# A change to a kernel

A Trainium2 kernel in raw Bass. Each change is traced through the code before it is run; then its result is given, and at the end why.

## The inputs

The reference program's inputs, by name, type and shape:

~~~text
L0_attn_x: float32 [8, 512, 128]
L0_attn_Wq: float32 [128, 128]
L0_attn_bq: float32 [128]
L0_attn_Wk: float32 [128, 128]
L0_attn_bk: float32 [128]
L0_attn_Wv: float32 [128, 128]
L0_attn_bv: float32 [128]
L0_attn_Wo: float32 [128, 128]
L0_attn_bo: float32 [128]
L0_ffn_conv_w: float32 [128, 128, 3]
L0_ffn_conv_b: float32 [128]
L0_ffn_wqkv: float32 [384, 128]
L0_ffn_bqkv: float32 [384]
L0_ffn_wo: float32 [128, 128]
L0_ffn_bo: float32 [128]
L0_ffn_ln1_g: float32 [128]
L0_ffn_ln1_b: float32 [128]
L0_ffn_gate_w: float32 [128, 8]
L0_ffn_gate_b: float32 [8]
L0_ffn_w1: float32 [8, 128, 512]
L0_ffn_b1: float32 [8, 512]
L0_ffn_w2: float32 [8, 512, 128]
L0_ffn_b2: float32 [8, 128]
L0_ffn_ln2_g: float32 [128]
L0_ffn_ln2_b: float32 [128]
~~~

## The kernel

This version passes the check below. Parts that the changes do not touch are left out, as marked.

~~~python
from contextlib import ExitStack
import numpy as np
import concourse.bass as bass
from concourse import mybir
ALU = mybir.AluOpType
ACT = mybir.ActivationFunctionType
AX = mybir.AxisListType
F32 = mybir.dt.float32
F32R = mybir.dt.float32r
BF16 = mybir.dt.bfloat16
B, S, D = 8, 512, 128
H, DH = 16, 8
E, FF = 8, 512
TC = S // 128
FC = FF // 128
G, HG = 4, 4
SEG, DIL = 64, 4
EPS = 1e-5
SCALE = float(DH) ** -0.5
UNITS = 2 * B
PART_OF_ROW = ((0, 0, 0, 1, 1, 2), (0, 1, 2, 0, 1, 0))
# ... lines 22 to 33 stand in the diff
class Unit:
    def __init__(self, number, parity):
        self.n, self.parity = number, parity
    def count(self, per_unit, k):
        return per_unit * self.n + k
def wait(eng, sem, value):
    if isinstance(value, int) and value <= 0:
        return
    eng.wait_ge(sem, value)
def macaron(nc, x, Wq, bq, Wk, bk, Wv, bv, Wo, bo, conv_w, conv_b, wqkv, bqkv, wo, bo2, ln1_g, ln1_b,
            gate_w, gate_b, w1, b1, w2, b2, ln2_g, ln2_b, out):
    with ExitStack() as ctx:
# ... lines 46 to 51 left out
        score1 = [psum("score1a"), psum("score1b")]
        score2 = [psum("score2a"), psum("score2b")]
# ... lines 54 to 56 left out
        misc = psum("misc")
# ... lines 58 to 60 left out
        cwh, cwl = sb("cwh", [128, 3, D], F32R), sb("cwl", [128, 3, D], F32R)
        qkh, qkl = sb("qkh", [128, 2, D], F32R), sb("qkl", [128, 2, D], F32R)
        wvT, woT = sb("wvT", [128, D]), sb("woT", [128, D])
        mwh, mwl = sb("mwh", [128, 3, D], F32R), sb("mwl", [128, 3, D], F32R)
        mwo = sb("mwo", [128, D])
        NV = E * FC + 8 + E
        cols = sb("cols", [128, NV])
# ... lines 68 to 72 left out
        ident, heads8 = sb("ident", [128, 128]), sb("heads8", [128, 128])
        dil_mask = sb("dil_mask", [128, DIL])
        minus_half, eps_t = sb("minus_half", [128, TC]), sb("eps_t", [128, TC])
        resid = sb("resid", [128, S])
        f_xn = sb("f_xn", [128, S])
# ... lines 78 to 82 left out
        Qp, Kp = sb("Qp", [128, H, S], BF16), sb("Kp", [128, H, S], BF16)
        V = [sb(f"V{p}", [128, TC, H, DH + 1]) for p in range(2)]
# ... lines 85 to 96 left out
        hid = sb("hid", [128, 2, S])
        hidh, hidl = sb("hidh", [128, RING, S], F32R), sb("hidl", [128, RING, S], F32R)
# ... lines 99 to 104 left out
        mq = rest
        NSG = S // SEG
# ... lines 107 to 112 stand in the diff
        mws = stage[:, 6 * D:9 * D].rearrange("p (j i) -> p j i", j=3)
        wo_raw = stage[:, 9 * D:10 * D]
        vec_rows = stage[0:NV, 10 * D:11 * D]
        dram = [nc.dram_tensor(f"{n}_dram", [3, H, DH, S], BF16).ap() for n in ("q_parts", "k_parts")]
        stream = nc.dram_tensor("stream_dram", [B, S, D], F32).ap()
        gate_dram = nc.dram_tensor("gate_dram", [E, S], F32).ap()
# ... lines 119 to 126 stand in the diff
            a_s1 a_max a_nmT a_m1 a_r1 a_m2 a_m3 a_m_in a_s2 a_exp a_pv a_ctx a_ctxT a_rden a_norm
            c_cT c_cTs c_x1 c_x1p c_xn c_xnT c_x1h c_x1f c_x1l gate_out gate_in
            c_gate f_in e_in e_stored m_in m_in2 m_stored c_lg c_gmax c_lg2 c_eg c_gsum c_ginv c_pr c_prT c_prTs
            h_mm h_hi h_full h_lo y_mm y_gated y_acc
            e_T e_t e_zn e_zg e_zb e_x
            m_xn m_xT m_xh m_xl m_q m_mq m_k m_qk m_s m_max m_sc m_ex m_sum m_inv m_wt m_w m_v m_o m_out m_t
            m_x
        """.split():
            assert n not in s, n
# ... lines 136 to 140 left out
        def rows_of(dram, b):
            at = dram[b:b + 1] if isinstance(b, int) else dram[bass.ds(b, 1)]
            return at.rearrange("a (c p) d -> p (a c) d", p=128)
        def chunks(tile):
            return tile[:].rearrange("p (c d) -> p c d", c=TC)
        s["ld_w"] = [sem(f"ld_w{k}") for k in range(GATE_RING)]
        LAST_UNIT = UNITS - 1
# ... lines 148 to 159 stand in the diff
            if back == "mid":
                return MID_FIRST <= i0 < MID_FIRST + B
            return 0 <= i0 - back <= LAST_UNIT
        def wait_misc(pe, tick, i, i0):
            before = [(t, b, n, per, k, 0) for t, b, n, per, k in misc_uses if t < tick]
            earlier = [(t, b, n, per, k, 1) for t, b, n, per, k in misc_uses]
            for t, b, n, per, k, ago in reversed(earlier + before):
                if in_iteration(i0 - ago, b):
                    u = i - ago - (MID_FIRST if b == "mid" else b)
# ... lines 169 to 176 stand in the diff
            for a, b in ((2, MID_FIRST), (MID_FIRST, MID_FIRST + B)):
                with eng.Fori(a, b, 2) as r:
# ... lines 179 to 182 left out
        def walk(i, parity, i0, unit_tick, mid_tick=None):
            for t in range(TICKS):
                if mid_tick and in_iteration(i0, "mid"):
                    mid_tick(t, Unit(i - MID_FIRST, parity), i, i0)
                for back in (2, 1, 0, -1):
                    if in_iteration(i0, back):
                        unit_tick(t + TICKS * back, Unit(i - back, (parity - back) % 2), t, i, i0)
        def staged(k):
            return gate_b128[:, k % GATE_RING, :], s["ld_w"][k % GATE_RING], 16 * (k // GATE_RING + 1)
        def split_of(k):
            if k < E:
                return [w[:, k * FF:(k + 1) * FF] for w in (w1h, w1l)]
            return [w[:, (k - E) * FC:(k - E + 1) * FC, :].rearrange("p f d -> p (f d)") for w in (w2h, w2l)]
        SPLIT_EVERY = TICKS // (2 * E)
        NM_AT = {17 + 16 * g: g for g in range(G)}
        CTX_AT = {44 + 16 * g: g for g in range(G)}
        LOADS_AT = {-16: 0, -6: 1, 9: 2, 25: 3}
        block = ctx.enter_context(nc.Block())
        @block.sync
        def _(sp):
            def load(dst, src, name):
# ... lines 204 to 209 stand in the diff
            load(vec_rows[V_BQ:V_BQ + 2, :], bqkv[0:2 * D].rearrange("(a n) -> a n", a=2), "ld_vec")
# ... lines 211 to 217 stand in the diff
                load(mws[:, k, :], v, "ld_mid")
            for dst, v in ((bv_b, bqkv[2 * D:3 * D]), (bo_b, bo2), (g2_b, ln2_g),
                           (b2_b, ln2_b), (mbo_b, bo)):
                load(dst[:], v.partition_broadcast(128), "ld_bc")
# ... lines 222 to 225 left out
            def wait_sp(sem, value):
                wait(sp, sem, value)
                sp.sem_inc(s["held_sp"], 1)
            def tick(T, u, t, i, i0):
                for k, at in ((0, 40 - TICKS), (1, 43 - TICKS)):
                    if T == at:
                        wait_sp(s["f_p3"], u.count(2, k + 1))
                        wait_sp(s["pack_in"], u.count(192 * G, 0))
                        sp.dma_start(dram[k].rearrange("a h d q -> (h d) a q"), parts[k][:]).then_inc(s["parts_out"], 16)
                if T in LOADS_AT:
# ... lines 236 to 242 stand in the diff
                        for row, part in enumerate(PART_OF_ROW[k]):
                            sp.dma_start(packed[row * DH:(row + 1) * DH, hs, :],
                                         dram[k][part, hs, :, :].rearrange("h d q -> d h q"))\
                                .then_inc(s["pack_in"], 16)
# ... lines 247 to 261 stand in the diff
                        wait_sp(s["y_gated"], u.count(8, half * GATE_RING))
                        if i0 < 2:
                            sp.wait_ge(s["set_wl"], 2 * E)
# ... lines 265 to 271 stand in the diff
                    else:
                        sp.wait_ge(s["ld_x"], 16)
                        wait_sp(s["m_stored"], (u.n - (B - 2)) * 16)
                        sp.dma_start(chunks(f_xn), rows_of(stream, u.n % B)).then_inc(s["f_in"], 16)
# ... lines 276 to 286 left out
            def mid(t, b, i, i0):
                if t == 0:
                    wait_sp(s["e_stored"], (b.n + 1) * 16)
                    wait_sp(s["m_out"], b.count(1, 0))
                    sp.dma_start(chunks(m_xn), rows_of(out, b.n % B)).then_inc(s["m_in"], 16)
# ... lines 292 to 298 stand in the diff
            run(sp, lambda i, p, i0: walk(i, p, i0, tick, mid))
            sp.wait_ge(s["e_stored"], 16 * UNITS)
        @block.gpsimd
        def _(pool):
            pool.memset(ident[:], 0.0).then_inc(s["ident0"], 1)
# ... lines 304 to 309 stand in the diff
            pool.wait_ge(s["heads0"], 3)
            blocks = heads8[:].rearrange("p (h d) -> p h d", d=DH)
            pool.affine_select(out=blocks, in_=blocks, compare_op=ALU.is_ge, fill=0.0, base=0,
                               pattern=[[-DH, H], [0, DH]], channel_multiplier=1).then_inc(s["heads1"], 1)
            pool.wait_ge(s["heads1"], 1)
# ... lines 315 to 317 left out
            pool.tensor_scalar(g2_b[:], g2_b[:], 0.5, None, ALU.mult).then_inc(s["g2_half"], 1)
            pool.tensor_scalar(b2_b[:], b2_b[:], 0.5, None, ALU.mult).then_inc(s["g2_half"], 1)
# ... lines 320 to 334 left out
                pool.tensor_tensor(ve[:], ve[:], minus_half[:], ALU.pow).then_inc(s[f"{key}_rs"], 1)
# ... lines 336 to 341 stand in the diff
                    inv_std("f", u.n)
# ... lines 343 to 355 stand in the diff
                    wait(pool, s["y_acc"], u.count(8, e))
                    ya = yacc[u.parity]
                    pool.tensor_tensor(ya[:], ya[:], gated[:], ALU.add).then_inc(s["y_acc"], 1)
# ... lines 359 to 370 left out
            def mid(t, b, i, i0):
                if t == 4:
                    inv_std("m", b.n)
# ... lines 374 to 386 stand in the diff
                    src, loaded, value = staged(k)
                    act.wait_ge(loaded, value)
                    act.activation(split_of(k)[0], src, ACT.Copy).then_inc(s["set_wh"], 1)
                if T == 26 - TICKS:
                    wait(act, s["f_xT"], u.count(1, 1))
                    wait(act, s["f_conv"], u.count(1, 0))
                    if in_iteration(i0, "mid"):
# ... lines 394 to 399 stand in the diff
                    act.activation(ch[:], misc[:], ACT.Identity, bias=col(V_CONV)).then_inc(s["f_ch"], 1)
# ... lines 401 to 403 left out
                for k, at, bias in ((0, 38 - TICKS, V_BQ), (1, 41 - TICKS, V_BK)):
# ... lines 405 to 408 left out
                            .then_inc(s["f_p1"], 1)
# ... lines 410 to 415 stand in the diff
                    wait(act, s["a_m_in"], u.count(48 * G, 48 * g))
                    act.activation(m_parts[:, 0, :], misc[0:HG * TC, 0:128], ACT.Copy).then_inc(s["a_m1"], 1)
                if T - 1 in NM_AT:
                    g = NM_AT[T - 1]
                    wait(act, s["a_r1"], u.count(4, g + 1))
                    act.activation(m_parts[:, 1, :], m_rest[:], ACT.Copy).then_inc(s["a_m2"], 1)
# ... lines 422 to 427 left out
                if T - 42 in (0, 16, 32, 48):
# ... lines 429 to 432 left out
                    act.activation(ctxT[:], ctx_ps[:], ACT.Copy).then_inc(s["a_ctx"], 1)
                if T == 95:
                    wait(act, s["c_cT"], u.count(1, 1))
                    act.activation(ctxT[:], misc[:], ACT.Copy).then_inc(s["c_cTs"], 1)
                if T == 110:
                    wait(act, s["c_xnT"], u.count(1, 1))
# ... lines 439 to 448 stand in the diff
                m = T - EXPERTS_AT
                if 0 <= m < 64 and m % 2 == 0:
                    n = m // 2
                    wait(act, s["h_mm"], u.count(32, n + 1))
                    wait(act, s["h_lo"], u.count(32, n - 1))
                    act.activation(hid[:, n % 2, :], hid_ps[:], ACT.Relu, bias=col(n)).then_inc(s["h_full"], 1)
                if T == 183:
                    wait(act, s["e_T"], u.count(1, 1))
                    if i0 < UNITS + 1:
                        wait(act, s["c_xnT"], u.n + 2)
                    act.activation(zn[:], misc[:], ACT.Copy).then_inc(s["e_t"], 1)
            def mid(t, b, i, i0):
                if t == 8:
                    wait(act, s["m_xT"], b.count(1, 1))
                    wait(act, s["f_conv"], i + 1)
                    act.activation(mxh, misc[:], ACT.Copy).then_inc(s["m_xh"], 1)
# ... lines 465 to 471 stand in the diff
                if i0 == 0:
                    act.wait_ge(s["set_oT"], 1)
                    act.wait_ge(s["set_ml"], 1)
                walk(i, p, i0, tick, mid)
# ... lines 476 to 508 stand in the diff
                    last = dve.bn_stats(st[:, c, :], src(c))
                last.then_inc(s[f"{key}_bn"], 1)
                wait(dve, s[f"{key}_bn"], n + 1)
                dve.sem_inc(s["held_dve"], 1)
                for c in range(TC):
                    last = dve.bn_aggr(mv[:, c, :], st[:, c, :])
                last.then_inc(s[f"{key}_mv"], 1)
            def normalise(key, n, dst, src, done):
                _, mv, rs, _ = ln[key]
                wait(dve, s[f"{key}_rs"], n + 1)
                for c in range(TC):
                    last = dve.tensor_scalar(chunk(dst, c), src(c), mv[:, c, 0:1], rs[:, c:c + 1],
# ... lines 521 to 538 stand in the diff
                    wait(dve, s["gate_in"], u.count(32, 16 * (e // GATE_RING + 1)))
                    wait(dve, s["y_acc"], u.count(8, e - 1))
                    dve.scalar_tensor_tensor(out=gated[:], in0=y_ps[:], scalar=col(V_B2 + e),
                                             in1=gate_b128[:, e % GATE_RING, :], op0=ALU.add, op1=ALU.mult)\
                        .then_inc(s["y_gated"], 1)
                if T == 184:
                    wait(dve, s["e_t"], u.count(1, 1))
# ... lines 546 to 592 left out
                if T == 110:
                    wait(dve, s["c_x1h"], u.count(1, 1))
                    wait(dve, s["e_T"], u.n - 1)
                    dve.tensor_scalar(yacc[u.parity][:], misc[:], col(V_G1), col(V_B1), ALU.mult, ALU.add)\
                        .then_inc(s["c_x1f"], 1)
                if T == 111:
# ... lines 599 to 605 stand in the diff
                        .then_inc(s["c_lg"], 1)
                    wait(dve, s["c_lg"], u.count(1, 1))
                    dve.tensor_reduce(gmax[:], lg[:], AX.X, ALU.max).then_inc(s["c_gmax"], 1)
# ... lines 609 to 615 stand in the diff
                    dve.reciprocal(ginv[:], gsum[:]).then_inc(s["c_ginv"], 1)
                    wait(dve, s["c_ginv"], u.count(1, 1))
                    dve.tensor_tensor(gate[u.parity][:], eg[:], ginv[:].unsqueeze(2).to_broadcast([128, TC, E]),
                                      ALU.mult).then_inc(s["c_pr"], 1)
                if T == 21 - TICKS:
                    wait(dve, s["f_in"], u.count(16, 16))
                    moments("f", u.n, lambda c: chunk(f_xn, c))
                if T == 23 - TICKS:
                    normalise("f", u.n, f_xn, lambda c: chunk(f_xn, c), "f_xn")
                if T == 26 - TICKS:
# ... lines 626 to 631 stand in the diff
                                             in1=ch[:].bitcast(F32), op0=ALU.add, op1=ALU.subtract)\
                        .then_inc(s["f_cl"], 1)
                for k, at, bias in ((0, 38 - TICKS, V_BQ), (1, 41 - TICKS, V_BK)):
                    if T == at:
                        wait(dve, s["f_p1"], u.count(2, k + 1))
                        wait(dve, s["f_p3"], u.count(2, k))
                        dve.scalar_tensor_tensor(out=rest[:], in0=misc[:], scalar=col(bias),
                                                 in1=parts[k][:, 0, :], op0=ALU.add, op1=ALU.subtract)\
                            .then_inc(s["f_r1"], 1)
                    if T == at + 1:
# ... lines 642 to 647 stand in the diff
                    dve.tensor_tensor(V[u.parity][:, :, :, 0:DH],
                                      misc[:].rearrange("p (c h d) -> p c h d", c=TC, h=H),
                                      bv_b[:].rearrange("p (h d) -> p h d", h=H).unsqueeze(1)
                                      .to_broadcast([128, TC, H, DH]), ALU.add).then_inc(s["f_vs"], 1)
# ... lines 652 to 655 left out
            def mid(t, b, i, i0):
# ... lines 657 to 661 left out
                if t == 8:
                    wait(dve, s["m_xh"], b.count(1, 1))
                    dve.tensor_tensor(mxl, misc[:], mxh.bitcast(F32), ALU.subtract).then_inc(s["m_xl"], 1)
                if t == 14:
                    wait(dve, s["m_k"], b.count(1, 1))
# ... lines 667 to 679 stand in the diff
                    dve.reciprocal(minv[:], msum[:]).then_inc(s["m_inv"], 1)
                    wait(dve, s["m_inv"], b.count(1, 1))
# ... lines 682 to 703 stand in the diff
            run(dve, lambda i, p, i0: walk(i, p, i0, tick, mid))
        @block.tensor
        def _(pe):
            def three(dst, hi, lo, rhi, rlo, start=True, stop=True):
# ... lines 708 to 731 stand in the diff
                    wait_misc(pe, t, i, i0)
                    wait(pe, s["f_xn"], u.count(1, 1))
# ... lines 734 to 739 stand in the diff
                    for j in range(3):
                        last = three(misc[:], cwh[:, j, :], cwl[:, j, :], xh[:, j:j + S], xl[:, j:j + S],
                                     start=(j == 0), stop=(j == 2))
                    last.then_inc(s["f_conv"], 1)
# ... lines 744 to 748 left out
                if T == 58 - TICKS:
                    wait_misc(pe, t, i, i0)
                    wait(pe, s["f_c"], u.count(1, 1))
                    for c in range(TC):
                        last = pe.matmul(chunk(misc, c), chunk(conv[p], c), wvT[:], start=True, stop=True)
# ... lines 754 to 759 left out
                if T in CTX_AT:
# ... lines 761 to 763 left out
                    for c in range(TC):
                        last = pe.transpose(chunk(misc, c), chunk(ctxT, c), ident[:])
                    last.then_inc(s["a_ctxT"], 1)
                if T == 95:
                    wait_misc(pe, t, i, i0)
                    wait(pe, s["a_norm"], u.count(4, 4))
                    for c in range(TC):
                        last = pe.transpose(chunk(misc, c), ctxs[:, c, :, :].rearrange("p h d -> p (h d)"), ident[:])
                    last.then_inc(s["c_cT"], 1)
                if T == 98:
                    wait_misc(pe, t, i, i0)
                    wait(pe, s["c_cTs"], u.count(1, 1))
                    for c in range(TC):
                        pe.matmul(chunk(misc, c), chunk(ctxT, c), woT[:], start=True, stop=False)
                        last = pe.matmul(chunk(misc, c), chunk(conv[p], c), ident[:], start=False, stop=True)
                    last.then_inc(s["c_x1"], 1)
                if T == 110:
                    wait_misc(pe, t, i, i0)
                    wait(pe, s["c_xn"], u.count(1, 1))
# ... lines 783 to 794 stand in the diff
                        last = pe.transpose(misc[0:E, c * 128:(c + 1) * 128], gate[p][:, c, :], ident[:])
                    last.then_inc(s["c_prT"], 1)
                if T == 183:
                    wait_misc(pe, t, i, i0)
                    wait(pe, s["y_acc"], u.count(8, 8))
                    for c in range(TC):
                        last = pe.transpose(chunk(misc, c), chunk(yacc[p], c), ident[:])
# ... lines 802 to 819 left out
                if 0 <= k < 64 and k % HG == 0:
# ... lines 821 to 828 left out
                    for j in range(HG):
                        last = pe.matmul(ctx_ps[32 * j:32 * j + DH + 1, :], V[p][:, kc, g * HG + j, :],
# ... lines 831 to 833 left out
                if 0 <= m < 64 and m % 2 == 0:
# ... lines 835 to 837 left out
                    if i0 < 2:
                        wait(pe, s["set_wl"], E)
                    wait(pe, s["h_full"], u.count(32, n))
                    w = slice(n * 128, (n + 1) * 128)
                    three(hid_ps[:], w1h[:, w], w1l[:, w], x1h[:], x1l[:]).then_inc(s["h_mm"], 1)
                m = T - EXPERTS_AT - DOWN_LAG
                if 0 <= m < 64 and m % 2 == 0:
                    n = m // 2
                    e, f = divmod(n, FC)
                    wait(pe, s["h_lo"], u.count(32, n + 1))
                    if f == 0:
                        wait(pe, s["y_gated"], u.count(8, e))
                        if i0 < 2:
                            wait(pe, s["set_wl"], 2 * E)
                    three(y_ps[:], w2h[:, n, :], w2l[:, n, :], hidh[:, n % RING, :], hidl[:, n % RING, :],
                          start=(f == 0), stop=(f == FC - 1)).then_inc(s["y_mm"], 1)
            def mid(t, b, i, i0):
                if t == 8:
                    wait_misc(pe, t, i, i0)
                    wait(pe, s["m_xn"], b.count(1, 1))
# ... lines 858 to 873 stand in the diff
                        last = pe.matmul(chunk(misc, c), chunk(m_xn, c), mwo[:], start=True, stop=True)
                    last.then_inc(s["m_out"], 1)
            run(pe, lambda i, p, i0: walk(i, p, i0, tick, mid))
# ... lines 877 to 892 left out
~~~

## The check

Each version is built for the chip and then run in the instruction-level simulator with its race detector on. The run must end, and the outputs must be finite and agree with the reference within bounds. A version can fail by a data race, a semaphore race, a deadlock, NaN or inf, wrong values, a read of memory that it has not written, or a refusal by the build. The simulator fills memory that was never written with NaN and refuses most reads of bytes that still belong to an earlier tile.

## Change 1, to the kernel above

~~~diff
--- before.py
+++ after.py
@@ -22,12 +22,12 @@
 PAIRS = len(PART_OF_ROW[0])
 SCORE_ROWS = 96
 MAX_ROW = 96
-ALL_ROWS = 128
+TWO_ONES = float(np.array([0x3F803F80], np.uint32).view(np.float32)[0])
 TICKS = 64
 P2_AT = 24
 PV_LAG = 5
 EXPERTS_AT = 112
-DOWN_LAG = 5
+DOWN_LAG = 7
 RING = 4
 GATE_RING = 4
 MID_FIRST = 6
@@ -107,6 +107,7 @@
         mmax, msum, minv, mwt = (sb(n, [128, NSG, DIL]) for n in ("mmax", "msum", "minv", "mwt"))
         ln = {k: (sb(f"{k}_st", [128, TC, 6]), sb(f"{k}_mv", [128, TC, 2]), sb(f"{k}_ve", [128, TC]),
                   sb(f"{k}_rs", [128, TC])) for k in ("f", "c", "e", "m")}
+        turned_vec, turned_conv, turned_qkv, turned_wo = score1[0], score1[1], score2[0], score2[1]
         stage = probs[:].rearrange("p a j q -> p (a j q)")
         conv_raw = stage[:, 0:3 * D].rearrange("p (i j) -> p i j", j=3)
         wqkv_raw = stage[:, 3 * D:6 * D].rearrange("p (j i) -> p j i", j=3)
@@ -119,8 +120,8 @@
         s = {}
         for n in """
             ld_x ld_vec ld_small ld_conv ld_qkv ld_wo ld_mid ld_bc
-            zero_v pack_zero ident0 ident_ready held_dve held_sp heads0 heads1 heads_ready mask_ready g2_half
-            set_vT set_cols set_cT set_ch set_cl set_qT set_qh set_ql set_wv set_oT set_wo set_mh set_ml
+            zero_v k_zero pack_zero ident0 ident_ready held_dve held_sp heads0 heads1 heads_ready mask_ready g2_half
+            set_vT set_cols set_cT set_ch set_cl set_qT set_qh set_ql set_oT set_mh set_ml
             set_wh set_wl
             f_bn f_mv f_ve f_rs c_bn c_mv c_ve c_rs e_bn e_mv e_ve e_rs m_bn m_mv m_ve m_rs
             f_xn f_xT f_xh f_xl f_conv f_c f_ch f_cl f_qk f_p1 f_r1 f_p2 f_p3 f_v f_vs parts_out pack_in
@@ -148,12 +149,12 @@
         misc_uses = sorted(
             [(17 + 16 * g - TICKS * b, b, "a_m3r", 4, g + 1) for g, b in ((0, 0), (1, 0), (2, 0), (3, 1))]
             + [(44 + 16 * g - TICKS * b, b, "a_norm", 4, g + 1) for g, b in ((0, 0), (1, 0), (2, 1), (3, 1))]
-            + [(31, 1, "c_cTs", 1, 1), (34, 1, "c_x1p", 1, 1), (46, 1, "c_x1f", 1, 1), (48, 1, "c_lg", 1, 1),
-               (53, 1, "c_prTs", 1, 1), (55, 2, "e_t", 1, 1)]
+            + [(31, 1, "c_cTs", 1, 1), (34, 1, "c_x1p", 1, 1), (46, 1, "c_x1f", 1, 1), (50, 1, "c_lg", 1, 1),
+               (54, 1, "c_prTs", 1, 1), (55, 2, "e_t", 1, 1)]
             + [(26, -1, "f_xl", 1, 1), (36, -1, "f_cl", 1, 1), (38, -1, "f_r1", 2, 1), (41, -1, "f_r1", 2, 2),
                (58, -1, "f_vs", 1, 1)]
             + [(8, "mid", "m_xl", 1, 1), (10, "mid", "m_mq", 1, 1), (14, "mid", "m_qk", 1, 1),
-               (18, "mid", "m_sc", 1, 1), (22, "mid", "m_o", 1, 1), (24, "mid", "m_t", 1, 1)],
+               (20, "mid", "m_sc", 1, 1), (23, "mid", "m_o", 1, 1), (27, "mid", "m_t", 1, 1)],
             key=lambda use: use[0])
         assert len({use[0] for use in misc_uses}) == len(misc_uses)
         def in_iteration(i0, back):
@@ -169,8 +170,6 @@
                     name = "a_r1" if n == "a_m3r" else n
                     wait(pe, s[name], per * u + k)
                     return
-            wait(pe, s["set_mh"], 1)
-            wait(pe, s["set_wo"], 1)
         def run(eng, iteration):
             for i in (-1, 0, 1):
                 iteration(i, i % 2, i)
@@ -204,6 +203,8 @@
                 sp.dma_start(dst, src).then_inc(s[name], 16)
             def row(v):
                 return v.rearrange("(a n) -> a n", a=1)
+            sp.dma_start(chunks(f_xn), rows_of(x, 0)).then_inc(s["f_in"], 16)
+            load(conv_raw, conv_w, "ld_conv")
             for r in range(0, E):
                 load(vec_rows[r * FC:(r + 1) * FC, :], b1[r].rearrange("(f p) -> f p", p=128), "ld_vec")
             load(vec_rows[V_CONV:V_CONV + 1, :], row(conv_b), "ld_vec")
@@ -211,7 +212,6 @@
             for k, v in ((V_G1, ln1_g), (V_B1, ln1_b), (V_MBQ, bq), (V_MBK, bk), (V_MBV, bv))[0:5]:
                 load(vec_rows[k:k + 1, :], row(v), "ld_vec")
             load(vec_rows[V_B2:V_B2 + E, :], b2, "ld_vec")
-            load(conv_raw, conv_w, "ld_conv")
             load(wqkv_raw, wqkv.rearrange("(j o) i -> o j i", j=3), "ld_qkv")
             load(wo_raw, wo, "ld_wo")
             for k, v in enumerate((Wq, Wk, Wv)):
@@ -236,7 +236,7 @@
                     g = LOADS_AT[T]
                     wait_sp(s["parts_out"], u.count(32, 32))
                     wait_sp(s["a_s2"], (u.n - 1) * 64 + 16 * g + 16)
-                    wait_sp(s["pack_zero"], 1)
+                    wait_sp(s["pack_zero"], 2)
                     wait_sp(s["pack_in"], u.count(192 * G, 192 * g))
                     hs = slice(g * HG, (g + 1) * HG)
                     for k, packed in ((0, Qp), (1, Kp)):
@@ -247,15 +247,15 @@
                 if T - 2 in NM_AT:
                     g = NM_AT[T - 2]
                     wait_sp(s["a_m3"], u.count(4, g + 1))
-                    wait_sp(s["pack_zero"], 1)
+                    wait_sp(s["pack_zero"], 2)
                     for part in range(3):
                         sp.dma_start(Qp[MAX_ROW + part:MAX_ROW + part + 1, g * HG:(g + 1) * HG, :],
                                      m_parts[:, part, :]).then_inc(s["a_m_in"], 16)
-                if T == 118:
+                if T == 119:
                     wait_sp(s["c_prTs"], u.count(1, 1))
                     wait_sp(s["gate_in"], u.count(32, 0))
                     sp.dma_start(gate_dram, gateT[:]).then_inc(s["gate_out"], 16)
-                for half, at in ((0, 119), (1, 150)):
+                for half, at in ((0, 120), (1, 151)):
                     if T == at:
                         es = slice(half * GATE_RING, (half + 1) * GATE_RING)
                         wait_sp(s["gate_out"], u.count(16, 16))
@@ -265,7 +265,7 @@
                         wait_sp(s["gate_in"], u.count(32, 16 * half))
                         sp.dma_start(gate_b128[:], gate_dram[es].partition_broadcast(128))\
                             .then_inc(s["gate_in"], 16)
-                if T == 18 - TICKS:
+                if T == 18 - TICKS and i0 >= 0:
                     wait_sp(s["f_xT"], u.count(1, 0))
                     if i0 < MID_FIRST:
                         sp.dma_start(chunks(f_xn), rows_of(x, u.n % B)).then_inc(s["f_in"], 16)
@@ -292,7 +292,7 @@
                 if t == 20:
                     wait_sp(s["e_stored"], (i - 2) * 16)
                     sp.dma_start(chunks(resid), rows_of(out, b.n % B)).then_inc(s["m_in2"], 16)
-                if t == 27:
+                if t == 30:
                     wait_sp(s["m_x"], b.count(1, 1))
                     sp.dma_start(rows_of(stream, b.n % B), chunks(resid)).then_inc(s["m_stored"], 16)
             sp.sem_inc(s["m_stored"], 16)
@@ -304,6 +304,7 @@
             pool.wait_ge(s["ident0"], 1)
             pool.affine_select(out=ident[:], in_=ident[:], compare_op=ALU.not_equal, fill=1.0, base=0,
                                pattern=[[-1, 128]], channel_multiplier=1).then_inc(s["ident_ready"], 1)
+            pool.memset(Qp[:].bitcast(F32), 0.0).then_inc(s["pack_zero"], 1)
             pool.memset(minus_half[:], -0.5).then_inc(s["heads0"], 1)
             pool.memset(eps_t[:], EPS).then_inc(s["heads0"], 1)
             pool.memset(heads8[:], 1.0).then_inc(s["heads0"], 1)
@@ -336,6 +337,11 @@
             def per_chunk(v):
                 return v[:].unsqueeze(1).to_broadcast([128, TC, D])
             def tick(T, u, t, i, i0):
+                if i0 == 0 and T == t and t % SPLIT_EVERY == 0:
+                    k = t // SPLIT_EVERY
+                    high, low = split_of(k)
+                    pool.wait_ge(s["set_wh"], k + 1)
+                    pool.tensor_tensor(low, staged(k)[0], high.bitcast(F32), ALU.subtract).then_inc(s["set_wl"], 1)
                 if i0 == 0 and T == t and t % SPLIT_EVERY == 1 and t // SPLIT_EVERY + GATE_RING < 2 * E:
                     load_expert(t // SPLIT_EVERY + GATE_RING)
                 if T == 22 - TICKS:
@@ -343,13 +349,13 @@
                 if T == 100:
                     inv_std("c", u.n)
                 m = T - EXPERTS_AT - 1
-                if 0 <= m < 64 and m % 2 == 0:
+                if 0 <= m < 64 and m % 2 == 0 and i0 < LAST_UNIT + (T - t) // TICKS:
                     n = m // 2
                     wait(pool, s["h_hi"], u.count(32, n + 1))
                     wait(pool, s["y_mm"], u.count(32, n + 1 - RING))
                     pool.tensor_tensor(hidl[:, n % RING, :], hid[:, n % 2, :], hidh[:, n % RING, :].bitcast(F32),
                                        ALU.subtract).then_inc(s["h_lo"], 1)
-                m = T - EXPERTS_AT - 12
+                m = T - EXPERTS_AT - DOWN_LAG - 7
                 if 0 <= m < 64 and m % 8 == 0:
                     e = m // 8
                     wait(pool, s["y_gated"], u.count(8, e + 1))
@@ -374,13 +380,14 @@
             run(pool, lambda i, p, i0: walk(i, p, i0, tick, mid))
         @block.scalar
         def _(act):
-            act.wait_ge(s["set_cT"], 1)
-            act.activation(cwh[:].rearrange("p j o -> p (j o)"), misc[:, 0:3 * D], ACT.Copy).then_inc(s["set_ch"], 1)
-            act.wait_ge(s["set_qT"], 1)
-            act.activation(qkh[:].rearrange("p j o -> p (j o)"), misc[:, 0:2 * D], ACT.Copy).then_inc(s["set_qh"], 1)
-            act.wait_ge(s["ld_mid"], 48)
-            act.activation(mwh[:], mws, ACT.Copy).then_inc(s["set_mh"], 1)
-            act.wait_ge(s["set_cols"], 1)
+            def set_up():
+                act.wait_ge(s["set_cT"], 1)
+                act.activation(cwh[:].rearrange("p j o -> p (j o)"), turned_conv[:, 0:3 * D], ACT.Copy)\
+                    .then_inc(s["set_ch"], 1)
+                act.wait_ge(s["set_qT"], 1)
+                act.activation(qkh[:].rearrange("p j o -> p (j o)"), turned_qkv[:, 0:2 * D], ACT.Copy)\
+                    .then_inc(s["set_qh"], 1)
+                act.wait_ge(s["set_cols"], 1)
             def tick(T, u, t, i, i0):
                 if i0 == 0 and T == t and t % SPLIT_EVERY == 0:
                     k = t // SPLIT_EVERY
@@ -394,6 +401,8 @@
                         wait(act, s["m_v"], i - MID_FIRST + 1)
                     wait(act, s["zero_v"], 1)
                     act.activation(xh[:, 1:S + 1], misc[:], ACT.Copy).then_inc(s["f_xh"], 1)
+                    if i0 < 0:
+                        set_up()
                 if T == 36 - TICKS:
                     wait(act, s["f_conv"], u.count(1, 1))
                     wait(act, s["f_qk"], u.count(2, 0))
@@ -410,6 +419,9 @@
                     if T == at + 1:
                         wait(act, s["f_r1"], u.count(2, k + 1))
                         act.activation(parts[k][:, 1, :], rest[:], ACT.Copy).then_inc(s["f_p2"], 1)
+                        if i0 < 0 and k == 1:
+                            act.wait_ge(s["ld_mid"], 48)
+                            act.activation(mwh[:], mws, ACT.Copy).then_inc(s["set_mh"], 1)
                 if T in NM_AT:
                     g = NM_AT[T]
                     wait(act, s["a_nmT"], u.count(4, g + 1))
@@ -439,10 +451,10 @@
                     wait(act, s["h_mm"], u.count(32, 0))
                     act.activation(x1h[:], misc[:], ACT.Identity, bias=col(V_B1), scale=col(V_G1))\
                         .then_inc(s["c_x1h"], 1)
-                if T == 113:
+                if T == 115:
                     wait(act, s["c_lg2"], u.count(1, 1))
                     act.activation(eg[:], lg2[:], ACT.Exp).then_inc(s["c_eg"], 1)
-                if T == 117:
+                if T == 118:
                     wait(act, s["c_prT"], u.count(1, 1))
                     wait(act, s["gate_out"], u.count(16, 0))
                     act.activation(gateT[:], misc[0:E, :], ACT.Copy).then_inc(s["c_prTs"], 1)
@@ -465,7 +477,7 @@
                 if t == 10:
                     wait(act, s["m_q"], b.count(1, 1))
                     act.activation(mq[:], misc[:], ACT.Identity, bias=col(V_MBQ)).then_inc(s["m_mq"], 1)
-                if t == 19:
+                if t == 21:
                     wait(act, s["m_sc"], b.count(1, 1))
                     act.activation(m_xn[:], m_xn[:], ACT.Exp, scale=SCALE).then_inc(s["m_ex"], 1)
             def iteration(i, p, i0):
@@ -476,33 +488,34 @@
             run(act, iteration)
         @block.vector
         def _(dve):
-            dve.memset(Kp[:].bitcast(F32), 0.0)
-            dve.memset(Qp[:].bitcast(F32), 0.0)
             for p in range(2):
                 dve.memset(V[p][:], 1.0)
             for z in (xh, xl):
                 dve.memset(z[:].bitcast(F32), 0.0)
             dve.memset(ctx_ps[:], 0.0).then_inc(s["zero_v"], 1)
-            dve.wait_ge(s["zero_v"], 1)
-            dve.memset(Kp[MAX_ROW:MAX_ROW + 3, :, :], 1.0).then_inc(s["pack_zero"], 1)
-            dve.wait_ge(s["set_vT"], 1)
-            dve.tensor_copy(cols[:], misc[:, 0:NV]).then_inc(s["set_cols"], 1)
-            dve.wait_ge(s["set_ch"], 1)
-            dve.tensor_tensor(cwl[:].rearrange("p j o -> p (j o)"), misc[:, 0:3 * D],
-                              cwh[:].bitcast(F32).rearrange("p j o -> p (j o)"), ALU.subtract)\
-                .then_inc(s["set_cl"], 1)
-            dve.wait_ge(s["set_qh"], 1)
-            dve.tensor_tensor(qkl[:].rearrange("p j o -> p (j o)"), misc[:, 0:2 * D],
-                              qkh[:].bitcast(F32).rearrange("p j o -> p (j o)"), ALU.subtract)
-            dve.tensor_copy(wvT[:], misc[:, 2 * D:3 * D]).then_inc(s["set_ql"], 1)
-            dve.wait_ge(s["set_oT"], 1)
-            dve.tensor_copy(woT[:], misc[:, 0:D]).then_inc(s["set_wo"], 1)
-            dve.wait_ge(s["set_mh"], 1)
-            dve.tensor_tensor(mwl[:], mws, mwh[:].bitcast(F32), ALU.subtract).then_inc(s["set_ml"], 1)
-            dve.wait_ge(s["heads_ready"], 1)
-            dve.tensor_reduce(dil_mask[:], heads8[:].rearrange("p (a r d) -> p r a d", r=DIL, d=DH), AX.XY,
-                              ALU.max).then_inc(s["mask_ready"], 1)
-            dve.wait_ge(s["ld_bc"], 16 * 6)
+            def set_up():
+                dve.wait_ge(s["set_vT"], 1)
+                dve.tensor_copy(cols[:], turned_vec[:, 0:NV]).then_inc(s["set_cols"], 1)
+                dve.wait_ge(s["set_ch"], 1)
+                dve.tensor_tensor(cwl[:].rearrange("p j o -> p (j o)"), turned_conv[:, 0:3 * D],
+                                  cwh[:].bitcast(F32).rearrange("p j o -> p (j o)"), ALU.subtract)\
+                    .then_inc(s["set_cl"], 1)
+                dve.wait_ge(s["set_qh"], 1)
+                dve.tensor_tensor(qkl[:].rearrange("p j o -> p (j o)"), turned_qkv[:, 0:2 * D],
+                                  qkh[:].bitcast(F32).rearrange("p j o -> p (j o)"), ALU.subtract)
+                dve.tensor_copy(wvT[:], turned_qkv[:, 2 * D:3 * D]).then_inc(s["set_ql"], 1)
+            def set_up_rest():
+                dve.wait_ge(s["set_oT"], 1)
+                dve.tensor_copy(woT[:], turned_wo[:, 0:D])
+                dve.wait_ge(s["set_mh"], 1)
+                dve.tensor_tensor(mwl[:], mws, mwh[:].bitcast(F32), ALU.subtract).then_inc(s["set_ml"], 1)
+                dve.wait_ge(s["heads_ready"], 1)
+                dve.tensor_reduce(dil_mask[:], heads8[:].rearrange("p (a r d) -> p r a d", r=DIL, d=DH), AX.XY,
+                                  ALU.max).then_inc(s["mask_ready"], 1)
+                dve.memset(Kp[:].bitcast(F32), 0.0).then_inc(s["k_zero"], 1)
+                dve.wait_ge(s["k_zero"], 1)
+                dve.memset(Kp[MAX_ROW:MAX_ROW + 3].bitcast(F32), TWO_ONES).then_inc(s["pack_zero"], 1)
+                dve.wait_ge(s["ld_bc"], 16 * 6)
             def moments(key, n, src):
                 st, mv, _, _ = ln[key]
                 for c in range(TC):
@@ -521,18 +534,17 @@
                                              ALU.subtract, ALU.mult)
                 last.then_inc(s[done], 1)
             def tick(T, u, t, i, i0):
-                if i0 == 0 and T == t and t % SPLIT_EVERY == 0:
-                    k = t // SPLIT_EVERY
-                    high, low = split_of(k)
-                    dve.wait_ge(s["set_wh"], k + 1)
-                    dve.tensor_tensor(low, staged(k)[0], high.bitcast(F32), ALU.subtract).then_inc(s["set_wl"], 1)
                 m = T - EXPERTS_AT - 1
                 if 0 <= m < 64 and m % 2 == 0:
                     n = m // 2
                     wait(dve, s["h_full"], u.count(32, n + 1))
                     wait(dve, s["y_mm"], u.count(32, n + 1 - RING))
                     dve.tensor_copy(hidh[:, n % RING, :], hid[:, n % 2, :]).then_inc(s["h_hi"], 1)
-                m = T - EXPERTS_AT - 11
+                    if i0 == LAST_UNIT + (T - t) // TICKS:
+                        wait(dve, s["h_hi"], u.count(32, n + 1))
+                        dve.tensor_tensor(hidl[:, n % RING, :], hid[:, n % 2, :],
+                                          hidh[:, n % RING, :].bitcast(F32), ALU.subtract).then_inc(s["h_lo"], 1)
+                m = T - EXPERTS_AT - DOWN_LAG - 6
                 if 0 <= m < 64 and m % 8 == 0:
                     e = m // 8
                     wait(dve, s["y_mm"], u.count(32, 4 * e + 4))
@@ -599,7 +611,7 @@
                     wait(dve, s["c_x1f"], u.count(1, 1))
                     dve.tensor_tensor(x1l[:], yacc[u.parity][:], x1h[:].bitcast(F32), ALU.subtract)\
                         .then_inc(s["c_x1l"], 1)
-                if T == 112:
+                if T == 114:
                     wait(dve, s["c_gate"], u.count(1, 1))
                     dve.tensor_tensor(lg[:], misc[:, 0:TC * E].rearrange("p (c e) -> p c e", c=TC),
                                       gb_b[:].unsqueeze(1).to_broadcast([128, TC, E]), ALU.add)\
@@ -609,7 +621,7 @@
                     wait(dve, s["c_gmax"], u.count(1, 1))
                     dve.tensor_tensor(lg2[:], lg[:], gmax[:].unsqueeze(2).to_broadcast([128, TC, E]),
                                       ALU.subtract).then_inc(s["c_lg2"], 1)
-                if T == 114:
+                if T == 116:
                     wait(dve, s["c_eg"], u.count(1, 1))
                     dve.tensor_reduce(gsum[:], eg[:], AX.X, ALU.add).then_inc(s["c_gsum"], 1)
                     wait(dve, s["c_gsum"], u.count(1, 1))
@@ -626,6 +638,8 @@
                     wait(dve, s["f_xh"], u.count(1, 1))
                     dve.tensor_tensor(xl[:, 1:S + 1], misc[:], xh[:, 1:S + 1].bitcast(F32), ALU.subtract)\
                         .then_inc(s["f_xl"], 1)
+                    if i0 < 0:
+                        set_up()
                 if T == 36 - TICKS:
                     wait(dve, s["f_c"], u.count(1, 1))
                     dve.scalar_tensor_tensor(out=cl[:], in0=misc[:], scalar=col(V_CONV),
@@ -642,6 +656,8 @@
                         wait(dve, s["f_p2"], u.count(2, k + 1))
                         dve.tensor_tensor(parts[k][:, 2, :], rest[:], parts[k][:, 1, :], ALU.subtract)\
                             .then_inc(s["f_p3"], 1)
+                        if i0 < 0 and k == 1:
+                            set_up_rest()
                 if T == 58 - TICKS:
                     wait(dve, s["f_v"], u.count(1, 1))
                     wait(dve, s["a_pv"], (u.n - 1) * 16)
@@ -667,13 +683,13 @@
                     wait(dve, s["m_mq"], b.count(1, 1))
                     dve.scalar_tensor_tensor(out=mq[:], in0=misc[:], scalar=col(V_MBK), in1=mq[:],
                                              op0=ALU.add, op1=ALU.mult).then_inc(s["m_qk"], 1)
-                if t == 18:
+                if t == 20:
                     wait(dve, s["m_s"], b.count(1, 1))
                     dve.tensor_reduce(mmax[:], by_offset(misc[:]), AX.X, ALU.max).then_inc(s["m_max"], 1)
                     wait(dve, s["m_max"], b.count(1, 1))
                     dve.tensor_tensor(by_offset(m_xn[:]), by_offset(misc[:]), over_steps(mmax), ALU.subtract)\
                         .then_inc(s["m_sc"], 1)
-                if t == 20:
+                if t == 22:
                     wait(dve, s["m_ex"], b.count(1, 1))
                     dve.tensor_reduce(msum[:], by_offset(m_xn[:]), AX.X, ALU.add).then_inc(s["m_sum"], 1)
                     wait(dve, s["m_sum"], b.count(1, 1))
@@ -682,22 +698,22 @@
                     wait(dve, s["mask_ready"], 1)
                     dve.tensor_tensor(mwt[:], minv[:], dil_mask[:].unsqueeze(1).to_broadcast([128, NSG, DIL]),
                                       ALU.mult).then_inc(s["m_wt"], 1)
-                if t == 21:
+                if t == 22:
                     wait(dve, s["m_wt"], b.count(1, 1))
                     dve.tensor_tensor(by_offset(m_xn[:]), by_offset(m_xn[:]), over_steps(mwt), ALU.mult)\
                         .then_inc(s["m_w"], 1)
-                if t == 22:
+                if t == 23:
                     wait(dve, s["m_v"], b.count(1, 1))
                     wait(dve, s["m_w"], b.count(1, 1))
                     dve.scalar_tensor_tensor(out=m_xn[:], in0=misc[:], scalar=col(V_MBV), in1=m_xn[:],
                                              op0=ALU.add, op1=ALU.mult).then_inc(s["m_o"], 1)
-                if t == 24:
+                if t == 27:
                     wait(dve, s["m_out"], b.count(1, 1))
                     dve.tensor_tensor(mq[:].rearrange("p (c d) -> p c d", c=TC),
                                       misc[:].rearrange("p (c d) -> p c d", c=TC),
                                       mbo_b[:].unsqueeze(1).to_broadcast([128, TC, D]), ALU.add)\
                         .then_inc(s["m_t"], 1)
-                if t == 26:
+                if t == 29:
                     wait(dve, s["m_t"], b.count(1, 1))
                     wait(dve, s["m_in2"], b.count(16, 16))
                     dve.tensor_tensor(resid[:], resid[:], mq[:], ALU.add).then_inc(s["m_x"], 1)
@@ -708,24 +724,22 @@
                 pe.matmul(dst, hi, rhi, start=start, stop=False)
                 pe.matmul(dst, hi, rlo, start=False, stop=False)
                 return pe.matmul(dst, lo, rhi, start=False, stop=stop)
+            def set_up():
+                pe.wait_ge(s["ld_vec"], 16 * (E + 8))
+                pe.transpose(turned_vec[:, 0:NV], vec_rows, ident[0:NV, 0:NV]).then_inc(s["set_vT"], 1)
+                pe.wait_ge(s["ld_conv"], 16)
+                for j in range(3):
+                    last = pe.transpose(turned_conv[:, j * D:(j + 1) * D], conv_raw[:, :, j], ident[:])
+                last.then_inc(s["set_cT"], 1)
+                pe.wait_ge(s["ld_qkv"], 16)
+                for j in range(3):
+                    last = pe.transpose(turned_qkv[:, j * D:(j + 1) * D], wqkv_raw[:, j, :], ident[:])
+                last.then_inc(s["set_qT"], 1)
+                pe.wait_ge(s["ld_wo"], 16)
+                pe.transpose(turned_wo[:, 0:D], wo_raw, ident[:]).then_inc(s["set_oT"], 1)
+                pe.wait_ge(s["ld_small"], 32)
+                pe.wait_ge(s["set_ql"], 1)
             pe.wait_ge(s["ident_ready"], 1)
-            pe.wait_ge(s["ld_vec"], 16 * (E + 8))
-            pe.transpose(misc[:, 0:NV], vec_rows, ident[0:NV, 0:NV]).then_inc(s["set_vT"], 1)
-            pe.wait_ge(s["set_cols"], 1)
-            pe.wait_ge(s["ld_conv"], 16)
-            for j in range(3):
-                last = pe.transpose(misc[:, j * D:(j + 1) * D], conv_raw[:, :, j], ident[:])
-            last.then_inc(s["set_cT"], 1)
-            pe.wait_ge(s["set_cl"], 1)
-            pe.wait_ge(s["ld_qkv"], 16)
-            for j in range(3):
-                last = pe.transpose(misc[:, j * D:(j + 1) * D], wqkv_raw[:, j, :], ident[:])
-            last.then_inc(s["set_qT"], 1)
-            pe.wait_ge(s["set_ql"], 1)
-            pe.wait_ge(s["ld_wo"], 16)
-            pe.transpose(misc[:, 0:D], wo_raw, ident[:]).then_inc(s["set_oT"], 1)
-            pe.wait_ge(s["set_ml"], 1)
-            pe.wait_ge(s["ld_small"], 32)
             def tick(T, u, t, i, i0):
                 p = u.parity
                 if T == 26 - TICKS:
@@ -734,6 +748,8 @@
                     for c in range(TC):
                         last = pe.transpose(chunk(misc, c), chunk(f_xn, c), ident[:])
                     last.then_inc(s["f_xT"], 1)
+                    if i0 < 0:
+                        set_up()
                 if T == 36 - TICKS:
                     wait_misc(pe, t, i, i0)
                     wait(pe, s["f_xl"], u.count(1, 1))
@@ -783,12 +799,12 @@
                     for c in range(TC):
                         last = pe.transpose(chunk(misc, c), chunk(x1n, c), ident[:])
                     last.then_inc(s["c_xnT"], 1)
-                if T == 112:
+                if T == 114:
                     wait_misc(pe, t, i, i0)
                     for c in range(TC):
                         last = pe.matmul(misc[:, c * E:(c + 1) * E], chunk(yacc[p], c), gws[:], start=True, stop=True)
                     last.then_inc(s["c_gate"], 1)
-                if T == 117:
+                if T == 118:
                     wait_misc(pe, t, i, i0)
                     wait(pe, s["c_pr"], u.count(1, 1))
                     for c in range(TC):
@@ -858,16 +874,16 @@
                     for c in range(TC):
                         last = pe.transpose(chunk(misc, c), chunk(m_xn, c), ident[:])
                     last.then_inc(s["m_xT"], 1)
-                for k, at, done in ((0, 10, "m_q"), (1, 14, "m_k"), (2, 22, "m_v")):
+                for k, at, done in ((0, 10, "m_q"), (1, 14, "m_k"), (2, 23, "m_v")):
                     if t == at:
                         wait_misc(pe, t, i, i0)
                         wait(pe, s["m_xl"], b.count(1, 1))
                         three(misc[:], mwh[:, k, :], mwl[:, k, :], mxh, mxl).then_inc(s[done], 1)
-                if t == 18:
+                if t == 20:
                     wait_misc(pe, t, i, i0)
                     wait(pe, s["m_qk"], b.count(1, 1))
                     pe.matmul(misc[:], heads8[:], mq[:], start=True, stop=True).then_inc(s["m_s"], 1)
-                if t == 24:
+                if t == 27:
                     wait_misc(pe, t, i, i0)
                     wait(pe, s["m_o"], b.count(1, 1))
                     for c in range(TC):
~~~

### Trace

1. The hunks in order.
 - Constants: `ALL_ROWS` removed, `TWO_ONES` added, `DOWN_LAG` 5 to 7.
 - `turned_*` name the four score PSUM tensors.
 - Semaphores: `k_zero` added, `set_wv` and `set_wo` removed.
 - `misc_uses` ticks: gate 48 to 50, prT 53 to 54, mid 18/22/24 to 20/23/27. The fallback waits of `wait_misc` are dropped.
 - SP: first `f_xn` and `conv_raw` loads moved up, `pack_zero` waited at 2, gate DMAs one tick later, x load only for `i0 >= 0`, stream store at 30.
 - Pool: `memset` of Qp, the expert weight splits, `h_lo` limited by unit, y add at `DOWN_LAG + 7`.
 - ACT, DVE, PE: set-up moved into iteration -1, ticks shifted. DVE takes `h_lo` for the last unit.

2. First load. The new DMA adds 16 to `f_in`. Unit 0 reaches T = 18 - 64 at i0 = -1, t = 18, where the guard now skips it. `moments("f")` waits `u.count(16, 16)` = 16 for unit 0, and unit 1's load is made at i0 = 0 as before. The counts agree.

3. Set-up order: can it deadlock? PE does `f_xT`, then the four transposes, then waits `set_ql`. ACT does `f_xh`, then waits `set_cT`, `set_qT`, `set_cols`. DVE waits `f_xh`, copies `cols`, waits `set_ch` and `set_qh`, then increments `set_ql`. PE issues every transpose before it waits, and SP's loads carry no waits, so there is no cycle. At t = 42 ACT increments `set_mh` after `f_p2`, and DVE increments `f_p3` before `set_up_rest`, so SP's `parts_out` stores are not blocked; its `pack_in` loads also wait for the `pack_zero` that `set_up_rest` gives, and no wait in there needs `pack_in`.

4. Are the set-up results ordered with their readers? PE's conv follows `set_ql`, which follows `cwl` on DVE, and DVE waited for `set_ch` and `set_qh`. DVE's own read `col(V_CONV)` at T = 36 - 64 follows `f_c`, hence ACT after `f_conv`, hence PE after `set_ql`; `cols` precedes that. ACT waited for `set_cols` itself.

 `stage` lies in `probs`. At i0 = 0 ACT waits `set_oT` and `set_ml` before its walk, so no exponential overwrites it early. The transposes of score banks 1a, 1b and 2a are read before `set_ql`. Bank 2b is read by `woT`, before DVE's `pack_zero` increment, which SP waits for before packing Q and K. A score that needs `pack_in` is therefore behind it. `woT` lost `set_wo`, but the later `pack_zero` of the same engine and that same chain cover its reader at T = 98.

5. Packing. Pool gives one `pack_zero` after Qp and DVE gives one after Kp rows 96 to 98. SP waits for 2, the total, so the wait cannot be met by only one of them. The ones follow `wait_ge(s["k_zero"], 1)`. `0x3F803F80` as fp32 is the bit pattern of two bf16 ones, and 512 bf16 per head is 256 fp32, so the values stay.

6. `misc` without the fallback. At i0 = -1, t = 26, only back -1 is live, and no such use has t < 26; nothing used `misc` before. The return without a wait is right. The new list of ticks is 1, 8, 10, 12, 14, 17, 20, 23, 26, 27, 28, 31, 33, 34, 36, 38, 41, 44, 46, 49, 50, 54, 55, 58, 60: all distinct. The mid chain runs m_s 20, exp 21, sum and weight 22, V 23, out 27, add 29, store 30, each after its producer. ACT's t = 26 wait on `m_v` meets a matmul of t = 23.

7. Expert pipeline with `DOWN_LAG` 7. Up n is at T = 112 + 2n, hi/lo n at 113 + 2n, down n at 119 + 2n. Hi n needs `y_mm` n + 1 - 4, so down n - 4, which PE places at 111 + 2n. Gating e is at 125 + 8e and needs down 4e + 3, also at 125 + 8e. Down 4(e+1) is at 127 + 8e after it. The last y add is at 182, before the transpose at 183. The second gate load at 151 follows gating 3 at 149 and precedes gating 4 at 157. No cycle arises.

8. Weight splits on Pool: `set_wh` k + 1 comes from ACT at the same tick, and each split goes before its reload. The operands are SBUF. The body of `load_expert` is left out, so nothing further rests on it.

9. `h_lo` now has two writers. Pool's test `i0 < LAST_UNIT + (T - t) // TICKS` means n < 15, and DVE's equality means n = 15. Exactly one engine does each item, 32 per unit. Pool's increments are 1 to 480, DVE's 481 to 512. Are all of Pool's ordered before DVE's first?

10. Iteration 16 is the meeting point. Unit 14 (back 2) has its last lo item, n = 31, at T = 175, t = 47 on Pool. Unit 15 (back 1) has its first, n = 0, at T = 113, t = 49 on DVE. Waits before DVE's increment 481:
 - `h_full` >= 481. ACT gave that after `wait(act, s["h_lo"], u.count(32, n - 1))`, which is 480 - 1 = 479.
 - `y_mm` >= 480 + 1 - 4 = 477. That is down n = 28 of unit 14, which waited `h_lo` >= 477.
 - `h_hi` >= 481, DVE's own.
 None reaches `h_lo` 480.

11. Could another path force 480? PE's up matmul 481 is at t = 48 and waits `h_full` >= 480, which ACT gave after `h_lo` >= 478. PE's down 480, which does need `h_lo` 480, is at T = 181, t = 53, after that. Pool's next y add is at T = 182, t = 54. DVE's gating of expert 7 is at T = 181, t = 53. The chain c_x1h, c_x1f, c_x1l of unit 15 runs at t = 46 and 47 through ACT and DVE, with no printed wait on Pool's item. So Pool's item 480 and DVE's item 481 are unordered.

12. Who is hurt: PE's `wait(pe, s["h_lo"], u.count(32, n + 1))` for unit 14, n = 31, asks for 480. ACT's wait for unit 15, n = 1, asks for 480 too. With Pool at 479, DVE's increment makes 480, and either wait passes while Pool may still be writing `hidl[:, 3, :]` and reading `hid[:, 1, :]`. Before the change only Pool incremented `h_lo`, so each value named one item. The Trainium skill's overview states that engines run their own streams and synchronise only through semaphores, so the two ticks between them prove nothing.

13. DVE's added pair itself is sound: the copy's `h_hi` is awaited before the subtraction, and hidl slot 0 is free by `y_mm` >= 477. The fault is only in the shared count.

14. Weighing: set-up, packing, misc order and the lag close. The hand-over of `h_lo` at unit 15 leaves the threshold 480 meetable by two unordered increments, which a check on semaphores sees whatever the actual timing. An unsynchronised use of `hidl` slot 3 is its consequence. The forecast is a semaphore race on `h_lo`; a left-out DVE wait on Pool's last item is the main way it could be absent.

Verdict before the run: it fails with a semaphore race (chance of passing: 20 in 100).

### Result

The version failed with a semaphore race.

~~~text
SemaphoreRace: Activation (I-7005) waits for semaphore $211 h_lo >= 480, which can be met by Pool (I-3072) (incremented it to 480) and also by DVE (I-11156) (incremented it to 481): on hardware the wait may pass after either.
~~~

## Trying a fix

Steps 10 to 12 found this. Activation's I-7005 is the wait for `h_lo` 480; Pool's I-3072 makes 480, DVE's I-11156 makes 481. DVE must wait for Pool's 480 before its first increment, which also protects PE's wait for 480.

~~~diff
--- before.py
+++ after.py
@@ -542,4 +542,5 @@
                     dve.tensor_copy(hidh[:, n % RING, :], hid[:, n % 2, :]).then_inc(s["h_hi"], 1)
                     if i0 == LAST_UNIT + (T - t) // TICKS:
+                        wait(dve, s["h_lo"], u.count(32, n))
                         wait(dve, s["h_hi"], u.count(32, n + 1))
                         dve.tensor_tensor(hidl[:, n % RING, :], hid[:, n % 2, :],
~~~

For unit 15, n = 0, DVE now waits for 480, which only Pool's last item can supply, so increment 481 follows it; later waits meet DVE's own earlier counts. Pool's item needs `h_hi` 480, issued by DVE two ticks earlier, and `y_mm` 477, so no cycle appears. The remaining risk is a second fault in the set-up or in left-out lines, hidden by this message; that is the smaller likelihood. Chance of passing: 85 in 100.

The patched version failed with a data race.

~~~text
RaceCondition: Single-core race (core 0)
WRITE(gated) without proper synchronization with prior op READ(gated) which is Pool instruction #788, but this WRITE is only synchronized with Pool instructions through #787.
Prior Instruction I-3087 :  PL TensorTensor wait:S[y_acc]>=120 out=[dt.float32@yacc1_set:[[512, 128], [1, 512]]] in=[dt.float32@yacc1_set:[[512, 128], [1, 512]], dt.float32@gated_set:[[512, 128], [1, 512]]] op=AluOpType.add  update:S[y_acc]++1
[cut]
~~~

### A second try, on top of the first

The run shows the `h_lo` race gone; another fault that it hid now shows. Pool's I-3087 waits for `y_acc` 120 = 8 * 15 + 0, so it is unit 15's add for expert 0 and makes 121. The text is cut before the write; it is likely DVE's gating for expert 1, whose `u.count(8, e - 1)` also asks for only 120. Earlier units were covered indirectly: `y_mm` followed `h_lo`, which Pool gave after that add. The change's DVE branch supplies `h_lo` in unit 15 and removes that path. The gating must itself wait for the add that last read `gated`, so `u.count(8, e)`: 121 for expert 1. One edit serves every expert, and mends the pipeline where its order was borrowed.

~~~diff
--- before.py
+++ after.py
@@ -551,5 +551,5 @@
                     wait(dve, s["y_mm"], u.count(32, 4 * e + 4))
                     wait(dve, s["gate_in"], u.count(32, 16 * (e // GATE_RING + 1)))
-                    wait(dve, s["y_acc"], u.count(8, e - 1))
+                    wait(dve, s["y_acc"], u.count(8, e))
                     dve.scalar_tensor_tensor(out=gated[:], in0=y_ps[:], scalar=col(V_B2 + e),
                                              in1=gate_b128[:, e % GATE_RING, :], op0=ALU.add, op1=ALU.mult)\
~~~

Pool's add for expert e - 1 makes exactly 8u + e, so the write of `gated` now follows its last reader. That add stands at T = 118 + 8e and gating at 125 + 8e; the add needs only the earlier gating, so no cycle arises, and expert 0 waits for the previous unit's last add. The remaining risk is another order that Pool's `h_lo` lent to left-out lines; the printed end chain runs through `y_acc` 128, which makes that less likely. Chance of passing: 84 in 100.

The patched version passed the check.

The run confirms both waits together in the simulator; it was not run on a chip. The patch cures both faults and keeps the split subtraction, giving up DVE's first unit-15 subtraction beside Pool's last item. For `h_lo`, a wait at n = 0 alone would do. "The add needs only the earlier gating" is false: Pool also has `wait(pool, s["y_acc"], u.count(8, e))`, which for e above 0 asks for Pool's own earlier add, so it makes no cycle. The first try's "`y_mm` 477" for Pool's item is false: for unit 14, n = 31, `u.count(32, n + 1 - RING)` is 476, and 477 is DVE's wait for item 481. The first try placed the remaining risk in the set-up or in left-out lines; the second fault stood in the printed gating. The message is cut before the write, so the gating for expert 1 is inferred, as the next printed write of `gated` after that add.

## Why change 1 failed

An increment that a `wait_ge` does not count is safe if ordered after that wait or after the increments it counts. That rule is settled from the tools' source; before the change Pool's own order met it. For a buffer, the next write must follow its last read. The Trainium skill's architecture overview says engines synchronise only through semaphores, so a chip could break `hidl`, `hid` or `gated`.

The trace in hindsight. Steps 10 to 12 decided the first fault, and step 12 names the very ACT wait. Step 13 is false: "The fault is only in the shared count." The second run showed a race on `gated`. Step 7 places the gating and the last add in time but never asks which wait protects `gated`: add e stands at T = 126 + 8e, and Pool's item n = 4e + 7, one tick later, carried its completion on. The first result settles step 14's doubt about left-out waits on `h_lo`. Step 8 left `load_expert` open; the patched version's run is clean there in the simulator.

To carry over. When part of a stage moves to another engine, check for every wait on the shared semaphore that each increment it does not count is ordered after the wait or after the increments it counts. Then list which buffers were protected merely because the moved increment followed their last use in the old engine's program order and was waited for, and see that some other order still protects each.
